# A change to a kernel

A Trainium2 kernel in Tile for eight cores. Each change is traced through the code before it is run; then its result is given, and at the end why.

## The inputs

From the reference program:

~~~python
kernel_name = 'mk_prb_d1_jaxref_r4_2c641e'
~~~

The reference program's inputs, by name, type and shape, before any split over the cores:

~~~text
L0_attn_x: bfloat16 [4, 2048, 256]
L0_attn_Wq: bfloat16 [256, 256]
L0_attn_bq: bfloat16 [256]
L0_attn_Wk: bfloat16 [256, 256]
L0_attn_bk: bfloat16 [256]
L0_attn_Wv: bfloat16 [256, 256]
L0_attn_bv: bfloat16 [256]
L0_ffn_g1: bfloat16 [256]
L0_ffn_Wq: bfloat16 [256, 256]
L0_ffn_Wdkv: bfloat16 [256, 128]
L0_ffn_Wuk: bfloat16 [128, 256]
L0_ffn_Wuv: bfloat16 [128, 256]
L0_ffn_Wo: bfloat16 [256, 256]
L0_ffn_g2: bfloat16 [256]
L0_ffn_gate_w: bfloat16 [256, 8]
L0_ffn_w1: bfloat16 [8, 256, 512]
L0_ffn_w2: bfloat16 [8, 512, 256]
~~~

## The kernel

This version passes the check below. Lines that stand in the diff are not repeated here, as marked.

~~~python
import contextlib
import ml_dtypes
import numpy as np
import concourse.bass as bass
from concourse import mybir
from concourse.kernels.custom_comms.mesh import tile_mesh_allgather_device
BF = mybir.dt.bfloat16
FP = mybir.dt.float32
HF = mybir.dt.float16
U32 = mybir.dt.uint32
ACT = mybir.ActivationFunctionType
OP = mybir.AluOpType
AX = mybir.AxisListType
CEN = 67.0
def input_shard_spec():
    return {"L0_attn_x": (("core_a", "core_b"), None, None)}
def _tables():
    r = np.arange(64)
    pm = np.zeros((2, 128, 64), np.float32)
    for h in range(2):
        pm[h, :64] = r[:, None] <= r[None, :]
        pm[h, 64:] = r[:, None] <= r[None, :] - (1 - h)
    pm = pm.astype(ml_dtypes.bfloat16)
    sm = np.zeros((2, 128, 2, 2, 64), np.float32)
    n = np.arange(128)
    for h in range(2):
        for kb in range(2):
            key = 64 * kb + r
            sm[h, :, kb, 0] = key[None, :] <= n[:, None]
            sm[h, :, kb, 1] = key[None, :] <= n[:, None] - (1 - h)
    sm = ((sm - 1.0) * 30000.0).reshape(2, 128, 256).astype(np.float16)
    p = np.arange(128)
    same = p[:, None] // 16 == p[None, :] // 16
    ch = np.zeros((128, 280), np.float16)
    ch[:, 0:128] = np.eye(128)
    ch[:, 128:256] = same
    ch[:, 256:272] = p[:, None] % 16 == np.arange(16)[None, :]
    ch[:, 272:280] = p[:, None] // 16 == np.arange(8)[None, :]
    cf = np.zeros((128, 9), np.float32)
    cf[16::32, 0] = 1.0
    cf[17::32, 0] = 1.0
    cf[:, 1:9] = np.arange(8)
    return pm, sm, ch, cf
class K:
    pass
def kernel(tc, ins, outs):
    nc = tc.nc
    out = outs[0]
    x = ins["L0_attn_x"]
    pm_np, sm_np, ch_np, cf_np = _tables()
    pid = nc.partition_id()
    h = pid % 2
    oh = 1 - h
    with contextlib.ExitStack() as es:
        cst = es.enter_context(tc.sbuf_pool(name="cst", bufs=1))
        per = es.enter_context(tc.sbuf_pool(name="per", bufs=1))
        wk = es.enter_context(tc.sbuf_pool(name="wk", bufs=2))
        lp = es.enter_context(tc.sbuf_pool(name="lp", bufs=1))
        ps_s = es.enter_context(tc.psum_pool(name="ps_s", bufs=2))
        ps_a = es.enter_context(tc.psum_pool(name="ps_a", bufs=1))
        ps_m = es.enter_context(tc.psum_pool(name="ps_m", bufs=3))
        dr = es.enter_context(tc.tile_pool(name="dr", bufs=1, space=bass.MemoryType.DRAM))
        def misc(shape, dt=FP):
            return ps_m.tile(shape, dt, name="m", tag="m")
        xv = x.rearrange("o (p n two) d -> n (o p) two d", n=128, two=2)
        xr = per.tile([128, 8, 256], BF, name="xr")
        xos = {}
        def load_x(G):
            xos[G] = wk.tile([128, 2, 256], BF, name="xo", tag="xo")
            for t_, e in ((xr[:, 2 * G:2 * G + 2], h), (xos[G][:], oh)):
                nc.sync.dma_start(out=t_, in_=xv[:, 2 * G:2 * G + 2, bass.ds(e, 1), :].rearrange("n p o d -> n p (o d)"))
        load_x(0)
        ch = cst.tile([128, 280], HF, name="ch")
        nc.scalar.dma_start(out=ch[:], in_=nc.inline_tensor(ch_np, name="c_ch")[:, :])
        ident, bt, delta, tsel = ch[:, 0:128], ch[:, 128:256], ch[:, 256:272], ch[:, 272:280]
        cf = cst.tile([128, 9], FP, name="cf")
        nc.scalar.dma_start(out=cf[:], in_=nc.inline_tensor(cf_np, name="c_cf")[:, :])
        kbias, iota8 = cf[:, 0:1], cf[:, 1:9]
        g1 = cst.tile([128, 2], BF, name="g1")
# ... lines 80 to 89 stand in the diff
        wuv = cst.tile([128, 256], BF, name="wuv")
        nc.scalar.dma_start(out=wuv[:], in_=ins["L0_ffn_Wuv"][:, :])
        pm = cst.tile([128, 64], BF, name="pm")
        pmd = nc.inline_tensor(pm_np, name="c_pm")
        nc.sync.dma_start(out=pm[:], in_=pmd[bass.ds(h, 1), :, :].rearrange("o p c -> (o p) c"))
        load_x(1)
        aw = {}
        ab = {}
        for s in "qkv":
            aw[s] = cst.tile([128, 2, 256], BF, name="aw" + s)
            nc.sync.dma_start(out=aw[s][:], in_=ins["L0_attn_W" + s].rearrange("(k p) d -> p k d", p=128))
            ab[s] = cst.tile([128, 2], BF, name="ab" + s)
            nc.sync.dma_start(out=ab[s][:], in_=ins["L0_attn_b" + s].rearrange("(k p) -> p k", p=128))
        wo = cst.tile([128, 2, 256], BF, name="wo")
        nc.sync.dma_start(out=wo[:], in_=ins["L0_ffn_Wo"].rearrange("(k p) d -> p k d", p=128))
        g2 = cst.tile([128, 2], BF, name="g2")
        nc.sync.dma_start(out=g2[:], in_=ins["L0_ffn_g2"].rearrange("(k p) -> p k", p=128))
        gw = cst.tile([128, 2, 8], BF, name="gw")
        nc.sync.dma_start(out=gw[:], in_=ins["L0_ffn_gate_w"].rearrange("(k p) d -> p k d", p=128))
        w1 = cst.tile([128, 8, 2, 512], BF, name="w1")
        w2 = cst.tile([128, 8, 4, 256], BF, name="w2")
        for e in range(8):
            nc.sync.dma_start(out=w1[:, e], in_=ins["L0_ffn_w1"][e].rearrange("(k p) d -> p k d", p=128))
            nc.sync.dma_start(out=w2[:, e], in_=ins["L0_ffn_w2"][e].rearrange("(k p) d -> p k d", p=128))
        neg = cst.tile([128, 8], FP, name="neg")
        nc.gpsimd.memset(neg[:], -0.5)
        wkp = cst.tile([128, 16, 32], BF, name="wkp")
        nc.vector.memset(wkp[:], 0.0)
        wqp = cst.tile([128, 2, 16, 32], BF, name="wqp")
        nc.gpsimd.memset(wqp[:], 0.0)
        amat = []
        for i in range(2):
            a = per.tile([128, 4, 4, 32], HF, name=f"amat{i}")
            nc.vector.memset(a[:], 0.0)
            nc.vector.memset(a[:, :, :, 17:18], -CEN)
# ... lines 125 to 132 stand in the diff
        nc.gpsimd.memset(va[:, :, :, 16:17], 1.0)
        g2f = cst.tile([128, 2], FP, name="g2f")
        nc.gpsimd.tensor_copy(g2f[:], g2[:])
# ... lines 136 to 162 stand in the diff
            mv = wk.tile([128, 4, 2], FP, name="mv", tag="mv")
            for i in range(4):
                st = wk.tile([128, 6], FP, name="st", tag="st")
                nc.vector.bn_stats(st[:], xs[i])
                nc.vector.bn_aggr(mv[:, i], st[:])
                if i % 2:
                    yield
            t = wk.tile([128, 2, 4], FP, name="t", tag="t")
            r = wk.tile([128, 2, 4], FP, name="r", tag="r")
            nb = wk.tile([128, 2, 4], FP, name="nb", tag="nb")
# ... lines 173 to 251 stand in the diff
        accs = {}
        def scores(G, s, ti, last, parts):
            ncol = sum(c for _, _, c in parts)
            ss = ps_s.tile([128, 2, 2, 256], FP, name="s", tag="s")
            pp = wk.tile([128, 2, 2, 256], BF, name="pp", tag="pp", bufs=4)
# ... lines 257 to 263 stand in the diff
            for kb, q0, c in parts:
                if kb >= 4 * G:
                    nc.gpsimd.tensor_tensor(out=pp[:, :, :, o:o + 64].rearrange("p a b c -> p (a b) c"), in0=pp[:, :, :, o:o + 64].rearrange("p a b c -> p (a b) c"), in1=pm[:, None, :].to_broadcast([128, 4, 64]), op=OP.mult)
                o += c
            return pp
        def values(G, s, ti, last, parts, pp):
            if ti == 0:
                acc = ps_a.tile([128, 2, 2, 2, 17], FP, name="acc", tag="acc")
                accs[0] = acc
                nc.tensor.matmul(acc[:].rearrange("p a b c d -> p (a b c d)"), lhsT=ident, rhs=zero[:], start=True, stop=False, skip_group_check=True)
            acc = accs[0]
            o = 0
            for kb, q0, c in parts:
                q = q0
                while q < 256:
                    qe = (q // 128 + 1) * 128
                    m = qe - q
                    for b in range(2):
                        for jj in range(2):
                            nc.tensor.matmul(acc[128 - m:128, q // 128, b, jj, :], lhsT=pp[:, b, jj, o + q - q0:o + qe - q0], rhs=va[:, kb, 4 * s + 2 * b + jj, :], start=False, stop=last, skip_group_check=True)
                    q = qe
                o += c
            if last:
                att = atts[G]
                rv = rl[:, G, s, :].rearrange("p (x j) -> p x j", x=2)
                av = acc[:].rearrange("p x b j d -> p x (b j) d")
                nc.vector.reciprocal(rv, av[:, :, :, 16])
                nc.vector.tensor_tensor(att[:, :, 64 * s:64 * s + 64].rearrange("p x (j d) -> p x j d", j=4), av[:, :, :, 0:16], rv.unsqueeze(3).to_broadcast([128, 2, 4, 16]), op=OP.mult)
        def flush(n):
            while len(pend) > n:
                values(*pend.pop(0))
        def mla(G):
            atts[G] = wk.tile([128, 2, 256], HF, name="att", tag="att", bufs=3)
            units = [[(kb, 0, 256)] for kb in range(4 * G)]
            units += [[(4 * G, 0, 256)], [(4 * G + 1, 64, 192), (4 * G + 3, 192, 64)], [(4 * G + 2, 128, 128)]]
            for s in range(4):
# ... lines 300 to 305 stand in the diff
        L = K()
        L.q8 = [lp.tile([128, 16, 32], HF, name=f"q8{i}") for i in range(2)]
        L.k8 = [lp.tile([128, 16, 32], HF, name=f"k8{i}") for i in range(2)]
        L.bds = [{s: lp.tile([128, 8, 16, 32], HF, name=f"bd{s}{i}") for s in "qkv"} for i in range(2)]
        L.dd = {s: dr.tile([256, 1024], HF, name="d" + s) for s in "qkv"}
        L.src = {s: L.dd[s][:].rearrange("(j d) t -> j d t" if s == "v" else "(i d) t -> d i t", d=16) for s in "qkv"}
        L.R = lp.tile([128, 16, 128], HF, name="R")
        def l0_clear():
            for i in range(2):
                for s in "qkv":
                    for t in range(0, 8, 2):
                        nc.gpsimd.memset(L.bds[i][s][:, t:t + 2].rearrange("p a b c -> p (a b c)").bitcast(FP), 0.0)
                        yield
        def l0_proj(G):
            xnT = wk.tile([128, 2, 256], HF, name="xnT", tag="xnT", bufs=1)
            pt = misc([128, 2, 2, 128], HF)
# ... lines 322 to 328 stand in the diff
                pq = misc([128, 2, 256])
# ... lines 330 to 336 stand in the diff
            for t in range(8):
                for s in "qkv":
                    src = L.src[s][:, :, 128 * t + 32 * qt:128 * t + 32 * qt + 32]
# ... lines 340 to 369 stand in the diff
            dn = misc([8, 512])
            nc.tensor.matmul(dn[:], lhsT=tselb[:], rhs=pt8[:].rearrange("p a b -> p (a b)"), start=True, stop=True)
# ... lines 372 to 384 stand in the diff
                pt = misc([128, 8, 128], HF)
                for i in range(8):
                    nc.tensor.transpose(pt[:, i, :], L.R[:, 8 * hh + i, :], ident)
                for i in range(8):
                    ii = 8 * hh + i
                    nc.vector.tensor_tensor(l0[:, :, 16 * ii:16 * ii + 16], pt[:, i, :].rearrange("p (t d) -> p t d", d=16), rd[:, ii, :].unsqueeze(2).to_broadcast([128, 8, 16]), op=OP.mult)
                    if i % 2:
                        yield
        ov = out.rearrange("b (p n two) d -> b n two p d", n=128, two=2)
        def moe(G):
# ... lines 395 to 456 stand in the diff
                for bb in range(2):
                    for m in range(4):
                        nc.tensor.matmul(py[:, bb, :], lhsT=hs[:, m, 128 * bb:128 * bb + 128], rhs=w2[:, e, m, :], start=(m == 0), stop=(m == 3))
                for bb in range(2):
                    nc.vector.scalar_tensor_tensor(out=ya[:, bb], in0=py[:, bb, :], scalar=comb[:, bb, e:e + 1], in1=ya[:, bb], op0=OP.mult, op1=OP.add)
            prev = None
            for e in range(8):
                hs = wk.tile([128, 4, 256], HF, name="hs", tag="hs")
                for m2 in range(2):
                    ph = misc([128, 2, 256])
                    for mm in range(2):
                        m = 2 * m2 + mm
                        for k in range(2):
                            nc.tensor.matmul(ph[:, mm], lhsT=w1[:, e, k, 128 * m:128 * m + 128], rhs=tT[:, k, :], start=(k == 0), stop=(k == 1))
                    th = wk.tile([128, 2, 256], HF, name="th", tag="th")
                    nc.scalar.activation(th[:], ph[:], ACT.Tanh, scale=0.5)
                    nc.vector.scalar_tensor_tensor(out=hs[:, 2 * m2:2 * m2 + 2, :], in0=th[:], scalar=1.0, in1=ph[:], op0=OP.add, op1=OP.mult)
                    yield
# ... lines 475 to 487 stand in the diff
                    pass
        def chain(*gens):
            for g in gens:
                yield from g
        def drive(main, nmain, back, nback):
            done, i, live = 0, 0, True
            for _ in main:
                i += 1
                while live and done * nmain < i * nback:
                    live = next(back, 1) is None
                    done += 1
            while live:
# ... lines 500 to 515 stand in the diff
            while la or lb:
                if la and (not lb or i * nb <= j * na):
                    la = next(a, 1) is None
                    i += 1
                else:
                    lb = next(b, 1) is None
# ... lines 522 to 534 stand in the diff
~~~

## The check

Each version is built for the chip and then run in the instruction-level simulator with its race detector on. The run must end, and the outputs must be finite and agree with the reference within bounds. A version can fail by a data race, a semaphore race, a deadlock, NaN or inf, wrong values, a read of memory that it has not written, or a refusal by the build. The simulator fills memory that was never written with NaN and refuses most reads of bytes that still belong to an earlier tile. Tile gives a tile its slot at its first write; tiles of one tag take their slots in the order in which the code first writes them, while other ready work may be reordered; a deadlock over slots is found when the kernel is built. The race detector takes semaphore waits and drains, with what follows from them, as order. Queue order serves between TensorE's matmuls and transposes, except in the row-tile case below; on another engine it does not order a compute instruction's write after an earlier compute instruction's read, whatever the distance. It also counts as data races, when nothing orders them, two engines on one PSUM bank and 32-partition quadrant, reads included; two matmuls from different row tiles of one tiling mode into one bank and quadrant; and two Pool instructions in which different Q7 cores both read or both write the same 16 partitions, the cores being counted from each operand's start partition. A wait on an engine's compute instruction covers its earlier compute instructions. Most reads of SBUF or PSUM bytes last written under another tensor's name are refused, padding included.

## Change 1, to the kernel above

~~~diff
--- before.py
+++ after.py
@@ -80,10 +80,11 @@
         nc.scalar.dma_start(out=g1[:], in_=ins["L0_ffn_g1"].rearrange("(k p) -> p k", p=128))
         wd = cst.tile([128, 2, 128], BF, name="wd")
         nc.scalar.dma_start(out=wd[:], in_=ins["L0_ffn_Wdkv"].rearrange("(k p) d -> p k d", p=128))
-        wq = cst.tile([128, 2, 256], BF, name="wq")
-        nc.scalar.dma_start(out=wq[:], in_=ins["L0_ffn_Wq"].rearrange("(k p) d -> p k d", p=128))
-        wuk = cst.tile([128, 256], BF, name="wuk")
-        nc.scalar.dma_start(out=wuk[:], in_=ins["L0_ffn_Wuk"][:, :])
+        wtmp = wk.tile([128, 3, 256], BF, name="wtmp", tag="ev", bufs=1)
+        wq = wtmp[:, 0:2]
+        nc.scalar.dma_start(out=wq, in_=ins["L0_ffn_Wq"].rearrange("(k p) d -> p k d", p=128))
+        wuk = wtmp[:, 2]
+        nc.scalar.dma_start(out=wuk, in_=ins["L0_ffn_Wuk"][:, :])
         sm = cst.tile([128, 256], HF, name="sm")
         smd = nc.inline_tensor(sm_np, name="c_sm")
         nc.sync.dma_start(out=sm[:], in_=smd[bass.ds(h, 1), :, :].rearrange("o p c -> (o p) c"))
@@ -125,8 +126,8 @@
             amat.append(a)
         g1f = cst.tile([128, 2], FP, name="g1f")
         nc.vector.tensor_copy(g1f[:], g1[:])
-        nc.vector.tensor_copy(wkp[:, :, 0:16], wuk[:].rearrange("p (h d) -> p h d", d=16))
-        nc.gpsimd.tensor_copy(wqp[:, :, :, 0:16], wq[:].rearrange("p k (h d) -> p k h d", d=16))
+        nc.vector.tensor_copy(wkp[:, :, 0:16], wuk.rearrange("p (h d) -> p h d", d=16))
+        nc.gpsimd.tensor_copy(wqp[:, :, :, 0:16], wq.rearrange("p k (h d) -> p k h d", d=16))
         zero = cst.tile([128, 136], HF, name="zero")
         nc.gpsimd.memset(zero[:], 0.0)
         va = per.tile([128, 16, 16, 17], HF, name="va")
@@ -136,27 +137,32 @@
         abf = cst.tile([128, 3, 2], FP, name="abf")
         for i, s in enumerate("qkv"):
             nc.gpsimd.tensor_copy(abf[:, i, :], ab[s][:])
+        abq = cst.tile([128, 2], FP, name="abq")
+        nc.gpsimd.tensor_scalar(abq[:], abf[:, 0, :], 0.25, None, op0=OP.mult)
         btb = cst.tile([128, 128], BF, name="btb")
         nc.gpsimd.tensor_copy(btb[:], bt)
         tselb = cst.tile([128, 8], BF, name="tselb")
         nc.gpsimd.tensor_copy(tselb[:], tsel)
         xn = per.tile([128, 8, 256], HF, name="xn")
         kT = per.tile([128, 4, 16, 128], HF, name="kT")
-        qz = [per.tile([128, 2, 4, 256], HF, name=f"qz{i}") for i in range(3)]
-        for i in range(3):
-            nc.gpsimd.memset(qz[i][:], 0.0)
-        def setup(G):
-            ev = [0]
-            def evac(out, in_, scale=None, bias=None):
-                ev[0] += 1
-                if G == 0 and ev[0] % 2 == 0:
+        qz = [per.tile([128, 4, 4, 256], HF, name=f"qz{i}") for i in range(2)]
+        for i in range(2):
+            (nc.vector if i == 0 else nc.gpsimd).memset(qz[i][:].rearrange("p a b c -> p (a b c)").bitcast(FP), 0.0)
+        S = [K() for _ in range(4)]
+        def evac(eng, out, in_, scale=None, bias=None):
+            if eng == "a":
+                if scale is None and bias is None:
+                    nc.scalar.copy(out, in_)
+                else:
                     nc.scalar.activation(out, in_, ACT.Identity, bias=0.0 if bias is None else bias, scale=1.0 if scale is None else scale)
-                elif scale is not None:
-                    nc.vector.tensor_scalar(out, in_, scale, None, op0=OP.mult)
-                elif bias is not None:
-                    nc.vector.tensor_scalar(out, in_, bias, None, op0=OP.add)
-                else:
-                    nc.vector.tensor_copy(out, in_)
+            elif scale is not None:
+                nc.vector.tensor_scalar(out, in_, scale, None, op0=OP.mult)
+            elif bias is not None:
+                nc.vector.tensor_scalar(out, in_, bias, None, op0=OP.add)
+            else:
+                nc.vector.tensor_copy(out, in_)
+        def norm(G):
+            o = S[G]
             if G in (1, 2):
                 load_x(G + 1)
             xs = [xr[:, 2 * G], xr[:, 2 * G + 1], xos[G][:, 0], xos[G][:, 1]]
@@ -173,79 +179,97 @@
             nc.vector.tensor_scalar(t[:, 0], mv[:, :, 1], 1.0 + 1e-6, 1e-11, op0=OP.mult, op1=OP.add)
             nc.vector.tensor_scalar(t[:, 1], mv[:, :, 1], 1e-5, None, op0=OP.add)
             nc.gpsimd.tensor_tensor(out=r[:].rearrange("p a b -> p (a b)"), in0=t[:].rearrange("p a b -> p (a b)"), in1=neg[:], op=OP.pow)
+            yield
             for a in range(2):
                 nc.vector.scalar_tensor_tensor(out=nb[:, a], in0=mv[:, :, 0], scalar=-1.0, in1=r[:, a], op0=OP.mult, op1=OP.mult)
+            us = []
+            for i in range(4):
+                u = wk.tile([128, 256], HF, name="u", tag="u", bufs=4)
+                eng = nc.gpsimd if (G or i == 3) else nc.vector
+                eng.tensor_scalar(u[:], xs[i], r[:, 0, i:i + 1], nb[:, 0, i:i + 1], op0=OP.mult, op1=OP.add)
+                us.append(u)
+            for p in range(2):
+                nc.gpsimd.tensor_scalar(xn[:, 2 * G + p], xr[:, 2 * G + p, :], r[:, 1, p:p + 1], nb[:, 1, p:p + 1], op0=OP.mult, op1=OP.add)
+            yield
+            yield
             pt = misc([128, 2, 4, 128], HF)
             for i in range(4):
-                u = wk.tile([128, 256], HF, name="u", tag="u", bufs=4)
-                (nc.vector if G == 0 else nc.gpsimd).tensor_scalar(u[:], xs[i], r[:, 0, i:i + 1], nb[:, 0, i:i + 1], op0=OP.mult, op1=OP.add)
                 for k in range(2):
-                    nc.tensor.transpose(pt[:, k, i, :], u[:, 128 * k:128 * k + 128], ident)
-            hT = wk.tile([128, 2, 512], HF, name="hT", tag="hT", bufs=1)
+                    nc.tensor.transpose(pt[:, k, i, :], us[i][:, 128 * k:128 * k + 128], ident)
+            o.hT = wk.tile([128, 2, 512], HF, name="hT", tag="hT", bufs=1)
             for k in range(2):
-                evac(hT[:, k], pt[:, k].rearrange("p a b -> p (a b)"), scale=g1f[:, k:k + 1])
-            yield
-            cT = wk.tile([128, 4, 2, 64], HF, name="cT", tag="cT")
+                evac("da"[k], o.hT[:, k], pt[:, k].rearrange("p a b -> p (a b)"), scale=g1f[:, k:k + 1])
+            yield
+        def setup(G):
+            hT = S[G].hT
+            cT = wk.tile([128, 4, 2, 64], HF, name="cT", tag="cT", bufs=1)
+            qT = wk.tile([128, 4, 256], HF, name="qT", tag="qT", bufs=1)
             pc = misc([128, 512])
             for k in range(2):
                 nc.tensor.matmul(pc[:], lhsT=wd[:, k, :], rhs=hT[:, k], start=(k == 0), stop=(k == 1))
-            evac(cT[:].rearrange("p a o c -> p o a c"), pc[:].rearrange("p (o a c) -> p o a c", o=2, c=64))
-            yield
-            qT = wk.tile([128, 4, 256], HF, name="qT", tag="qT", bufs=1)
+            evac("d", cT[:].rearrange("p a o c -> p o a c"), pc[:].rearrange("p (o a c) -> p o a c", o=2, c=64))
             for g2_ in range(2):
                 pq = misc([128, 2, 256])
                 for gg in range(2):
                     g = 2 * g2_ + gg
                     for k in range(2):
                         nc.tensor.matmul(pq[:, gg], lhsT=wqp[:, k, 4 * g:4 * g + 4, :].rearrange("p a c -> p (a c)"), rhs=hT[:, k, 0:256], start=(k == 0), stop=(k == 1))
-                evac(qT[:, 2 * g2_:2 * g2_ + 2, :], pq[:], scale=0.25)
+                evac("ad"[g2_], qT[:, 2 * g2_:2 * g2_ + 2, :], pq[:], scale=0.25)
                 yield
             for g in range(4):
                 pk = misc([128, 512])
                 nc.tensor.matmul(pk[:], lhsT=wkp[:, 4 * g:4 * g + 4, :].rearrange("p a c -> p (a c)"), rhs=cT[:].rearrange("p a o c -> p (a o c)"), start=True, stop=True)
-                evac(kT[:, g, 4 * G:4 * G + 4, :].rearrange("p a c -> p (a c)"), pk[:], bias=kbias)
-                yield
-            for p in (2 * G, 2 * G + 1):
+                evac("ad"[g % 2], kT[:, g, 4 * G:4 * G + 4, :].rearrange("p a c -> p (a c)"), pk[:], bias=kbias)
+                yield
+            def sample(p, j):
                 a = amat[p % 2]
-                for j in range(4):
-                    best = None
-                    nk = 2 if p == 0 else 1
-                    for kb in range(nk):
-                        ss = misc([128, 4, 128])
-                        if p == 0:
-                            nc.tensor.matmul(ss[:], lhsT=ident, rhs=sm[:, None, 128 * kb:128 * kb + 128].to_broadcast([128, 4, 128]), start=True, stop=False, skip_group_check=True)
-                        for g in range(4):
-                            nc.tensor.matmul(ss[:, g], lhsT=qT[32 * j:32 * j + 18, g, 128 * (p % 2):128 * (p % 2) + 128], rhs=kT[32 * j:32 * j + 18, g, kb, :], start=(p != 0), stop=True, skip_group_check=True)
-                        if nk == 1:
-                            nc.vector.tensor_reduce(out=a[:, :, j, 16], in_=ss[:], axis=AX.X, op=OP.max, negate=True)
+                best = None
+                for kb in range(2 if p == 0 else 1):
+                    ss = misc([128, 4, 128])
+                    if p == 0:
+                        nc.tensor.matmul(ss[:], lhsT=ident, rhs=sm[:, None, 128 * kb:128 * kb + 128].to_broadcast([128, 4, 128]), start=True, stop=False, skip_group_check=True)
+                    for g in range(4):
+                        nc.tensor.matmul(ss[:, g], lhsT=qT[32 * j:32 * j + 18, g, 128 * (p % 2):128 * (p % 2) + 128], rhs=kT[32 * j:32 * j + 18, g, kb, :], start=(p != 0), stop=True, skip_group_check=True)
+                    if p:
+                        nc.vector.tensor_reduce(out=a[:, :, j, 16], in_=ss[:], axis=AX.X, op=OP.max, negate=True)
+                    else:
+                        rm = wk.tile([128, 4], FP, name="rm", tag="rm", bufs=4)
+                        nc.vector.tensor_reduce(out=rm[:], in_=ss[:], axis=AX.X, op=OP.max, negate=True)
+                        if best is None:
+                            best = rm
                         else:
-                            rm = wk.tile([128, 4], FP, name="rm", tag="rm", bufs=4)
-                            nc.vector.tensor_reduce(out=rm[:], in_=ss[:], axis=AX.X, op=OP.max, negate=True)
-                            if best is None:
-                                best = rm
-                            else:
-                                nc.vector.tensor_tensor(a[:, :, j, 16], best[:], rm[:], op=OP.min)
-                    yield
+                            nc.vector.tensor_tensor(a[:, :, j, 16], best[:], rm[:], op=OP.min)
+            def augment(p):
                 pa = misc([128, 4, 128])
                 for g in range(4):
-                    nc.tensor.matmul(pa[:, g, :], lhsT=a[:, g].rearrange("p a c -> p (a c)"), rhs=ident, start=True, stop=True)
+                    nc.tensor.matmul(pa[:, g, :], lhsT=amat[p % 2][:, g].rearrange("p a c -> p (a c)"), rhs=ident, start=True, stop=True)
                 qp = qT[:, :, 128 * (p % 2):128 * (p % 2) + 128]
                 nc.vector.tensor_tensor(qp, qp, pa[:], op=OP.add)
-                yield
-            for j in range(4):
-                nc.sync.dma_start(out=qz[G % 3][32 * j:32 * j + 32, j % 2], in_=qT[32 * j:32 * j + 32])
-            yield
-            for k2 in range(2):
+            def value(k2):
                 pv = misc([128, 2, 256])
                 for kk in range(2):
                     nc.tensor.matmul(pv[:, kk], lhsT=cT[:, 2 * k2 + kk].rearrange("p o c -> p (o c)"), rhs=wuv[:], start=True, stop=True)
                 kb = 4 * G + 2 * k2
-                evac(va[:, kb:kb + 2, :, 0:16], pv[:].rearrange("p k (h d) -> p k h d", d=16))
-                yield
-            for p in range(2):
-                nc.gpsimd.tensor_scalar(xn[:, 2 * G + p], xr[:, 2 * G + p, :], r[:, 1, p:p + 1], nb[:, 1, p:p + 1], op0=OP.mult, op1=OP.add)
-            yield
-            yield from l0_proj(G)
+                evac("a", va[:, kb:kb + 2, :, 0:16], pv[:].rearrange("p k (h d) -> p k h d", d=16))
+            for j in range(4):
+                sample(2 * G, j)
+                yield
+            value(0)
+            yield
+            for j in range(4):
+                sample(2 * G + 1, j)
+                if j == 0:
+                    augment(2 * G)
+                yield
+            value(1)
+            yield
+            augment(2 * G + 1)
+            S[G].qT = qT
+            yield
+        def publish(G):
+            for j in range(4):
+                nc.sync.dma_start(out=qz[G % 2][32 * j:32 * j + 32, j], in_=S[G].qT[32 * j:32 * j + 32])
+            yield
         rl = per.tile([128, 4, 4, 8], FP, name="rl")
         atts = {}
         pend = []
@@ -257,7 +281,8 @@
             o = 0
             for kb, q0, c in parts:
                 for b in range(2):
-                    nc.tensor.matmul(ss[:, b, :, o:o + c], lhsT=kT[64 * b:64 * b + 64, s, kb, :], rhs=qz[G % 3][64 * b:64 * b + 64, :, s, q0:256], start=True, stop=True, skip_group_check=True)
+                    w = slice(64 * b, 64 * b + 64) if G == 3 else slice(0, 128)
+                    nc.tensor.matmul(ss[:, b, :, o:o + c], lhsT=kT[w, s, kb, :], rhs=qz[G % 2][w, 2 * b:2 * b + 2, s, q0:256], start=True, stop=True, skip_group_check=True)
                 o += c
             nc.scalar.activation(pp[:, :, :, :ncol], ss[:, :, :, :ncol], ACT.Exp)
             o = 0
@@ -300,6 +325,7 @@
                 for ti, parts in enumerate(units):
                     a = (G, s, ti, ti == len(units) - 1, parts)
                     pend.append(a + (scores(*a),))
+                    yield
                     flush(2)
                     yield
         l0 = per.tile([128, 8, 256], HF, name="l0")
@@ -322,7 +348,8 @@
             for ii in range(2):
                 for k in range(2):
                     nc.tensor.transpose(pt[:, k, ii, :], xn[:, 2 * G + ii, 128 * k:128 * k + 128], ident)
-            nc.vector.tensor_copy(xnT[:], pt[:].rearrange("p k a b -> p k (a b)"))
+            evac("a", xnT[:], pt[:].rearrange("p k a b -> p k (a b)"))
+            yield
             yield
             for i, s in enumerate("qkv"):
                 sb = wk.tile([128, 2, 256], HF, name="sb", tag="sb")
@@ -330,7 +357,10 @@
                 for m in range(2):
                     for k in range(2):
                         nc.tensor.matmul(pq[:, m], lhsT=aw[s][:, k, 128 * m:128 * m + 128], rhs=xnT[:, k], start=(k == 0), stop=(k == 1))
-                    nc.vector.tensor_scalar(sb[:, m], pq[:, m], abf[:, i, m:m + 1], 0.25 if s == "q" else 1.0, op0=OP.add, op1=OP.mult)
+                    if m == 0:
+                        nc.vector.tensor_scalar(sb[:, m], pq[:, m], abf[:, i, m:m + 1], 0.25 if s == "q" else 1.0, op0=OP.add, op1=OP.mult)
+                    else:
+                        nc.scalar.activation(sb[:, m], pq[:, m], ACT.Identity, bias=(abq if s == "q" else abf[:, i])[:, m:m + 1], scale=0.25 if s == "q" else 1.0)
                 nc.sync.dma_start(out=L.dd[s][:].rearrange("(m p) t -> p m t", p=128)[:, :, 256 * G:256 * G + 256], in_=sb[:])
                 yield
         def l0_fetch(qt):
@@ -340,30 +370,31 @@
                     nc.sync.dma_start(out=L.bds[qt % 2][s][16 * t:16 * t + 16, t], in_=src)
                     if s != "v":
                         nc.sync.dma_start(out=(L.q8 if s == "q" else L.k8)[qt % 2][16 * t:16 * t + 16], in_=src)
-        def l0_quarter(qt):
-            bds, q8, k8 = L.bds[qt % 2], L.q8[qt % 2], L.k8[qt % 2]
-            def block(s, gi):
-                return bds[s][:, :, :, gi].rearrange("p a b -> p (a b)")
-            def sweep(o, w, r, **kw):
-                for gi in range(32):
-                    nc.tensor.matmul(o[:, gi, :], lhsT=block(w, gi), rhs=r(gi), stop=True, skip_group_check=True, **kw)
-                    if gi % 8 == 7:
-                        yield
+        Q = [K() for _ in range(4)]
+        def sweep(qt, o, s, r, **kw):
+            for gi in range(32):
+                nc.tensor.matmul(o[:, gi, :], lhsT=L.bds[qt % 2][s][:, :, :, gi].rearrange("p a b -> p (a b)"), rhs=r(gi), stop=True, skip_group_check=True, **kw)
+                if gi % 8 == 7:
+                    yield
+        def l0_max(qt):
             s8 = misc([128, 32, 16])
-            yield from sweep(s8, "q", lambda gi: k8[:, :, gi], start=True)
+            yield from sweep(qt, s8, "q", lambda gi: L.k8[qt % 2][:, :, gi], start=True)
             nm = wk.tile([128, 32], FP, name="nm", tag="nm")
             nc.vector.tensor_reduce(out=nm[:], in_=s8[:], axis=AX.X, op=OP.max, negate=True)
-            md = wk.tile([128, 32, 16], HF, name="md", tag="md")
-            nc.vector.tensor_tensor(md[:], nm[:].unsqueeze(2).to_broadcast([128, 32, 16]), delta[:, None, :].to_broadcast([128, 32, 16]), op=OP.mult)
-            yield
+            Q[qt].md = wk.tile([128, 32, 16], HF, name="md", tag="md")
+            nc.vector.tensor_tensor(Q[qt].md[:], nm[:].unsqueeze(2).to_broadcast([128, 32, 16]), delta[:, None, :].to_broadcast([128, 32, 16]), op=OP.mult)
+            yield
+        def l0_exp(qt):
             st8 = misc([128, 32, 16])
-            nc.tensor.matmul(st8[:].rearrange("p a b -> p (a b)"), lhsT=bt, rhs=md[:].rearrange("p a b -> p (a b)"), start=True, stop=False, skip_group_check=True)
-            yield from sweep(st8, "k", lambda gi: q8[:, :, gi], start=False)
-            pt8 = wk.tile([128, 32, 16], BF, name="pt8", tag="pt8")
-            nc.scalar.activation(pt8[:], st8[:], ACT.Exp)
-            yield
+            nc.tensor.matmul(st8[:].rearrange("p a b -> p (a b)"), lhsT=bt, rhs=Q[qt].md[:].rearrange("p a b -> p (a b)"), start=True, stop=False, skip_group_check=True)
+            yield from sweep(qt, st8, "k", lambda gi: L.q8[qt % 2][:, :, gi], start=False)
+            Q[qt].pt8 = wk.tile([128, 32, 16], BF, name="pt8", tag="pt8")
+            nc.scalar.activation(Q[qt].pt8[:], st8[:], ACT.Exp)
+            yield
+        def l0_out(qt):
+            pt8 = Q[qt].pt8
             o8 = misc([128, 32, 16])
-            yield from sweep(o8, "v", lambda gi: pt8[:, gi, :], start=True)
+            yield from sweep(qt, o8, "v", lambda gi: pt8[:, gi, :], start=True)
             nc.vector.tensor_copy(L.R[:, :, 32 * qt:32 * qt + 32].rearrange("p i g -> p g i"), o8[:])
             if qt % 2 == 0:
                 L.dn = wk.tile([8, 16, 64], HF, name="dn", tag="hT", bufs=1)
@@ -372,13 +403,13 @@
             o = 32 * (qt % 2)
             nc.scalar.copy(L.dn[:, :, o:o + 32].rearrange("p i g -> p g i"), dn[:].rearrange("p (g i) -> p g i", i=16))
             yield
-            if qt % 2:
-                h0 = 32 * (qt - 1)
-                pd = misc([128, 16, 8], HF)
-                for i in range(16):
-                    nc.tensor.transpose(pd[h0:h0 + 64, i, :], L.dn[:, i, :], ident[0:8, 0:8])
-                nc.vector.reciprocal(rd[h0:h0 + 64], pd[h0:h0 + 64])
-                yield
+        def l0_recip(qt):
+            h0 = 32 * (qt - 1)
+            pd = misc([128, 16, 8], HF)
+            for i in range(16):
+                nc.tensor.transpose(pd[h0:h0 + 64, i, :], L.dn[:, i, :], ident[0:8, 0:8])
+            nc.vector.reciprocal(rd[h0:h0 + 64], pd[h0:h0 + 64])
+            yield
         rd = per.tile([128, 16, 8], FP, name="rd")
         def l0_finish():
             for hh in range(2):
@@ -395,62 +426,77 @@
             att = atts[G]
             tT = wk.tile([128, 2, 256], HF, name="tT", tag="tT")
             ya = wk.tile([128, 2, 256], FP, name="ya", tag="ya")
-            yo = wk.tile([128, 2, 256], BF, name="yo", tag="yo")
             comb = wk.tile([128, 2, 8], FP, name="comb", tag="comb")
+            aTs, x2s, rqs, u2s = [], [], [], []
             for bb in range(2):
-                p = 2 * G + bb
                 pt = misc([128, 2, 128], HF)
                 for k in range(2):
                     nc.tensor.transpose(pt[:, k, :], att[:, bb, 128 * k:128 * k + 128], ident)
                 aT = wk.tile([128, 2, 128], HF, name="aT", tag="aT")
-                nc.vector.tensor_copy(aT[:], pt[:])
-                yield
+                evac("da"[bb], aT[:], pt[:])
+                aTs.append(aT)
+            yield
+            for bb in range(2):
+                p = 2 * G + bb
                 pw = misc([128, 256])
                 for k in range(2):
-                    nc.tensor.matmul(pw[:], lhsT=aT[:, k, :], rhs=wo[:, k, :], start=(k == 0), stop=(k == 1))
+                    nc.tensor.matmul(pw[:], lhsT=aTs[bb][:, k, :], rhs=wo[:, k, :], start=(k == 0), stop=(k == 1))
                 x2 = wk.tile([128, 256], FP, name="x2", tag="x2")
                 nc.vector.tensor_tensor(x2[:], pw[:], xn[:, p], op=OP.add)
+                x2s.append(x2)
+            yield
+            ms = wk.tile([128, 2], FP, name="ms", tag="ms")
+            rq = wk.tile([128, 2], FP, name="rq", tag="rq")
+            mv = wk.tile([128, 2, 2], FP, name="mv2", tag="mv2")
+            for bb in range(2):
                 st = wk.tile([128, 6], FP, name="st2", tag="st2")
-                mv = wk.tile([128, 2], FP, name="mv2", tag="mv2")
-                nc.vector.bn_stats(st[:], x2[:])
-                nc.vector.bn_aggr(mv[:], st[:])
-                ms = wk.tile([128, 1], FP, name="ms", tag="ms")
-                rq = wk.tile([128, 1], FP, name="rq", tag="rq")
-                nc.vector.tensor_tensor(ms[:], mv[:, 0:1], mv[:, 0:1], op=OP.mult)
-                nc.vector.scalar_tensor_tensor(out=ms[:], in0=ms[:], scalar=1e-6, in1=mv[:, 1:2], op0=OP.add, op1=OP.add)
-                yield
-                nc.gpsimd.tensor_tensor(out=rq[:], in0=ms[:], in1=neg[:, 0:1], op=OP.pow)
+                nc.vector.bn_stats(st[:], x2s[bb][:])
+                nc.vector.bn_aggr(mv[:, bb], st[:])
+            nc.vector.tensor_tensor(ms[:], mv[:, :, 0], mv[:, :, 0], op=OP.mult)
+            nc.vector.scalar_tensor_tensor(out=ms[:], in0=ms[:], scalar=1e-6, in1=mv[:, :, 1], op0=OP.add, op1=OP.add)
+            nc.gpsimd.tensor_tensor(out=rq[:], in0=ms[:], in1=neg[:, 0:2], op=OP.pow)
+            for bb in range(2):
+                nc.gpsimd.tensor_tensor(out=ya[:, bb], in0=x2s[bb][:], in1=xr[:, 2 * G + bb, :], op=OP.add)
+            yield
+            yield
+            for bb in range(2):
                 u2 = wk.tile([128, 256], HF, name="u2", tag="u2")
-                nc.vector.tensor_scalar(u2[:], x2[:], rq[:], None, op0=OP.mult)
-                pt2 = misc([128, 2, 128], HF)
+                nc.vector.tensor_scalar(u2[:], x2s[bb][:], rq[:, bb:bb + 1], None, op0=OP.mult)
+                u2s.append(u2)
+            yield
+            pt2 = misc([128, 2, 2, 128], HF)
+            for bb in range(2):
                 for k in range(2):
-                    nc.tensor.transpose(pt2[:, k, :], u2[:, 128 * k:128 * k + 128], ident)
-                for k in range(2):
-                    nc.vector.tensor_scalar(tT[:, k, 128 * bb:128 * bb + 128], pt2[:, k, :], g2f[:, k:k + 1], None, op0=OP.mult)
-                yield
-                pl = misc([128, 8])
-                for k in range(2):
-                    nc.tensor.matmul(pl[:], lhsT=tT[:, k, 128 * bb:128 * bb + 128], rhs=gw[:, k, :], start=(k == 0), stop=(k == 1))
-                lg = wk.tile([128, 8], FP, name="lg", tag="lg")
+                    nc.tensor.transpose(pt2[:, k, bb, :], u2s[bb][:, 128 * k:128 * k + 128], ident)
+            for k in range(2):
+                evac("ad"[k], tT[:, k, :], pt2[:, k].rearrange("p a b -> p (a b)"), scale=g2f[:, k:k + 1])
+            yield
+            def route():
+                pl = misc([128, 2, 8])
+                for bb in range(2):
+                    for k in range(2):
+                        nc.tensor.matmul(pl[:, bb], lhsT=tT[:, k, 128 * bb:128 * bb + 128], rhs=gw[:, k, :], start=(k == 0), stop=(k == 1))
+                lg = wk.tile([128, 2, 8], FP, name="lg", tag="lg")
                 nc.vector.tensor_copy(lg[:], pl[:])
-                mx = wk.tile([128, 8], FP, name="mx", tag="mx")
-                nc.vector.max(mx[:], lg[:])
-                ix = wk.tile([128, 8], U32, name="ix", tag="ix")
-                nc.vector.max_index(ix[:], mx[:], lg[:])
-                yield
-                ixf = wk.tile([128, 2], FP, name="ixf", tag="ixf")
-                nc.vector.tensor_copy(ixf[:], ix[:, 0:2])
-                e2 = wk.tile([128, 4], FP, name="e2", tag="e2")
-                nc.vector.tensor_tensor(e2[:, 0:1], mx[:, 1:2], mx[:, 0:1], op=OP.subtract)
-                nc.scalar.activation(e2[:, 0:1], e2[:, 0:1], ACT.Exp)
-                nc.vector.tensor_scalar(e2[:, 1:2], e2[:, 0:1], 2.0, 2.0, op0=OP.mult, op1=OP.add)
-                nc.vector.reciprocal(e2[:, 2:3], e2[:, 1:2])
-                nc.vector.tensor_tensor(e2[:, 3:4], e2[:, 0:1], e2[:, 2:3], op=OP.mult)
+                mx = wk.tile([128, 2, 8], FP, name="mx", tag="mx")
+                ix = wk.tile([128, 2, 8], U32, name="ix", tag="ix")
+                for bb in range(2):
+                    nc.vector.max(mx[:, bb], lg[:, bb])
+                    nc.vector.max_index(ix[:, bb], mx[:, bb], lg[:, bb])
+                ixf = wk.tile([128, 2, 2], FP, name="ixf", tag="ixf")
+                nc.vector.tensor_copy(ixf[:], ix[:, :, 0:2])
+                e2 = wk.tile([128, 4, 2], FP, name="e2", tag="e2")
+                nc.vector.tensor_tensor(e2[:, 0], mx[:, :, 1], mx[:, :, 0], op=OP.subtract)
+                nc.scalar.activation(e2[:, 0], e2[:, 0], ACT.Exp)
+                yield
+                nc.vector.tensor_scalar(e2[:, 1], e2[:, 0], 2.0, 2.0, op0=OP.mult, op1=OP.add)
+                nc.vector.reciprocal(e2[:, 2], e2[:, 1])
+                nc.vector.tensor_tensor(e2[:, 3], e2[:, 0], e2[:, 2], op=OP.mult)
                 cb = wk.tile([128, 2, 8], FP, name="cb", tag="cb")
-                for r in range(2):
-                    nc.vector.tensor_scalar(cb[:, r], iota8, ixf[:, r:r + 1], e2[:, 2 + r:3 + r], op0=OP.is_equal, op1=OP.mult)
-                nc.vector.tensor_tensor(comb[:, bb], cb[:, 0], cb[:, 1], op=OP.add)
-                nc.gpsimd.tensor_tensor(out=ya[:, bb], in0=x2[:], in1=xr[:, p, :], op=OP.add)
+                for bb in range(2):
+                    for r in range(2):
+                        nc.vector.tensor_scalar(cb[:, r], iota8, ixf[:, bb, r:r + 1], e2[:, 2 + r, bb:bb + 1], op0=OP.is_equal, op1=OP.mult)
+                    nc.vector.tensor_tensor(comb[:, bb], cb[:, 0], cb[:, 1], op=OP.add)
                 yield
             def down(e, hs):
                 py = misc([128, 2, 256])
@@ -475,13 +521,19 @@
                 if prev is not None:
                     down(*prev)
                     yield
+                else:
+                    yield from route()
                 prev = (e, hs)
             down(*prev)
-            nc.vector.tensor_tensor(yo[:], ya[:], l0[:, 2 * G:2 * G + 2], op=OP.add)
+            S[G].ya = ya
+        def gather(G):
+            yo = wk.tile([128, 2, 256], BF, name="yo", tag="yo", bufs=1)
+            nc.vector.tensor_tensor(yo[:], S[G].ya[:], l0[:, 2 * G:2 * G + 2], op=OP.add)
             ev = wk.tile([128, 8, 512], BF, name="ev", tag="ev", bufs=1)
             tile_mesh_allgather_device(tc, ev[:], yo[:].rearrange("p a d -> p (a d)"), "R p f -> S p R f", replica_groups=[list(range(8))])
             for r in range(8):
                 nc.sync.dma_start(out=ov[r // 2, :, r % 2, 2 * G:2 * G + 2, :], in_=ev[:, r, :].rearrange("q (p d) -> q p d", d=256))
+            yield
         def run(*gens):
             for g in gens:
                 for _ in g:
@@ -500,16 +552,16 @@
                 live = next(back, 1) is None
                 done += 1
             print("steps", i, nmain, done, nback)
-        def l0_all():
-            l0_fetch(0)
-            l0_fetch(1)
-            yield
-            for qt in range(4):
-                yield from l0_quarter(qt)
-                if qt < 2:
-                    l0_fetch(qt + 2)
-                    yield
-            yield from l0_finish()
+        def pause(n):
+            for _ in range(n):
+                yield
+        def l0_half(a):
+            for f in (l0_max, l0_exp, l0_out):
+                for qt in (a, a + 1):
+                    yield from f(qt)
+                    if f is l0_out and a == 0:
+                        l0_fetch(qt + 2)
+            yield from l0_recip(a + 1)
         def mix(a, na, b, nb):
             i = j = 0
             la = lb = True
@@ -522,13 +574,19 @@
                     j += 1
                 yield
             print("mix", i, na, j, nb)
+        def late():
+            l0_fetch(0)
+            l0_fetch(1)
+            yield
         ET = mybir.EngineType
-        run(setup(0))
+        run(norm(0))
         with tc.manual_schedule(engines={ET.PE, ET.Activation, ET.DVE, ET.Pool}):
-            drive(mla(0), 12, setup(1), 29)
-            drive(mla(1), 28, chain(l0_clear(), setup(2), setup(3)), 81)
-            drive(mla(2), 44, mix(l0_all(), 75, moe(0), 34), 109)
+            run(mix(chain(setup(0), publish(0)), 19, norm(1), 7))
+            drive(mla(0), 24, mix(chain(l0_proj(0), setup(1), publish(1), l0_proj(1)), 29, norm(2), 7), 37)
+            drive(mla(1), 56, mix(chain(setup(2), publish(2), l0_proj(2), setup(3), l0_proj(3), late()), 47, chain(norm(3), l0_clear()), 31), 79)
+            run(publish(3))
+            drive(mla(2), 88, mix(chain(l0_half(0), pause(10), l0_half(2), l0_finish()), 81, moe(0), 32), 114)
             flush(0)
-            drive(mla(3), 60, chain(moe(1), moe(2)), 67)
+            drive(mla(3), 120, chain(gather(0), moe(1), gather(1), moe(2), gather(2)), 65)
             flush(0)
-            run(moe(3))
+            run(chain(moe(3), gather(3)))
~~~

### Trace

1. Hunks in order.
   - `wq`/`wuk` become views of `wtmp`, tag "ev".
   - `abq` is new. `qz` goes from three buffers to two of `[128, 4, 4, 256]`. `evac` takes an engine letter.
   - `setup` splits into `norm`, `setup` and `publish`, with `cT` at bufs=1.
   - `scores` gets the row slice `w`. `mla` gets one more yield.
   - `l0_proj` shares work with ScalarE. `l0_quarter` is split in four.
   - `moe` is batched over `bb`, with a `route` generator. `gather` is separate, with `yo` at bufs=1.
   - The driver at the end is new.

2. `wtmp`: do its readers finish before `ev` takes the slot? Both DMAs fill all 3x256 columns. The readers are the two `tensor_copy` lines into `wkp` and `wqp`, written long before `gather(0)`. The tile is 1536 bytes in an 8192-byte slot. `ev` is a later tile of the tag, so its slot waits for those copies, just as the second `ev` waited for the first in the older code.

3. Space, in bytes per partition, rounded up to 32.
   - cst: `w1` and `w2` 32768, `aw` 3072, `wqp` 2048, `wkp` 1024, `wo` 1024, the rest 3232; together 43168.
   - per: `xr` 4096, `amat` 2048, `va` 8704, `xn` 4096, `kT` 16384, `qz` 2x8192, `rl` 512, `l0` (HF) 4096, `rd` 512; together 56832.
   - lp: `q8` and `k8` 4096, `bds` 49152, `R` 4096; together 57344.
   - wk: `pp` 8192, `ev` 8192, `ya` 4096, `hs` 4096, `att` 3072; ten at 2048 (`xo`, `u`, `qT`, `hT`, `sb`, `md`, `pt8`, `tT`, `x2`, `th`); five at 1024 (`cT`, `xnT`, `yo`, `aT`, `u2`); small ones 1728; together 54976.
   - Total 212320. The Trainium skill gives about 208 KiB usable. It fits with about 500 to spare, and the older version sums to 211584.

4. `qz`: are the unwritten planes finite and zero? The memset covers all 4096 HF as 2048 FP. `publish` writes rows 32j..32j+31 of plane j only. With `w = slice(0, 128)` and b=0, planes 0 and 1 are nonzero only on rows 0..31 and 32..63, so each head gets its own product. `kT` rows past 16 hold zero plus `kbias`, all finite. For G=3, rows 64b..64b+63 meet planes 2b and 2b+1. The two row tiles write `ss[:, 0]` and `ss[:, 1]`, 2048 bytes each, hence separate banks.

5. Is two `qz` buffers enough? `publish(2)` writes `qz[0]` inside `drive(mla(1), ...)`, after all of `mla(0)`'s scores have been issued. `publish(3)` writes `qz[1]` after `mla(1)` ends; pending `values` calls do not read `qz`. `publish(1)` writes `qz[1]` while `mla(0)` reads `qz[0]`. Each write follows its old readers in program order, so Tile can add the wait.

6. Can `hT`, bufs=1, deadlock under fixed order? A new `hT` is written in `norm`'s sixth step (j=5).
   - First mix: b runs at j=5 only when 7i > 95, i >= 14. `setup(0)` reads `hT` in its first two steps.
   - `mla(0)`: 7i > 145, i >= 21. `l0_proj(0)` takes 5 steps, so `setup(1)` reads in steps 6 and 7.
   - `mla(1)`: 31i > 235, i >= 8. `setup(2)` reads in steps 1 and 2. `setup(3)` starts at i=23, which needs 713 <= 47j, j >= 16, so `norm(3)` is done.
   - The later `L.dn` tiles of the tag come after `setup(3)`, and `l0_recip(1)` comes before the second `L.dn`.

7. `late()` must follow every `l0_clear` memset, or the blocks are wiped after the fetch. `setup` yields 17 times, `publish` 1, `l0_proj` 5, so `late` runs at i=45. That needs 1395 <= 47j, so j >= 30. `norm(3)` gives 6 yields and `l0_clear` 24, so exactly the last memset has been issued. This is tight, but it holds.

8. Other slots in fixed order.
   - `pp`: pend reaches three at the new yield, with four buffers.
   - `u`: four live, four buffers.
   - `qT` and `cT`: one `setup` at a time, with `publish(G)` before the next.
   - `md` and `pt8`: two quarters live per half, two buffers.
   - `x2`, `aT` and `u2`: two each.
   - "m", three slots: a sweep holds one across yields and `moe` or `setup` holds one only within a step.
   - PSUM is 4+1+3 = 8 banks.

9. Two engines now read one bank, as in `pq[:, 0]` on VectorE and `pq[:, 1]` on ScalarE, and `pt` in `norm` and `pt2` in `moe`. Is that a collision? The pairs lie in one tile, and Tile serializes same-bank accesses of two engines within a tensor. PE writing m=1 beside the VectorE read of m=0 falls under the same rule.

10. `setup` body. `augment(2G)` changes `qT` columns 0..127, while `sample(2G+1, j)` reads 128..255. `amat[0]` and `amat[1]` are separate, and every column j is set before its `augment`. For p=0 two `rm` tiles meet in `OP.min`, as before. `value` reads `cT` before the next `setup`. `abq` is 0.25 times the bias, so scale 0.25 gives (pq+b)/4.

11. Layer 0. `l0_fetch(qt + 2)` follows `l0_out(qt)`, the last reader of `bds[qt % 2]`; `q8` and `k8` were read earlier. `l0_recip(1)` covers rows 0..63 and `l0_recip(3)` rows 64..127, before `l0_finish`.

12. `moe`. Is `comb` ready for `down(0)`? `route` runs to its end in the e=0 trip; `down(0)` is in e=1. `pl` holds two groups in one bank, the first finished before the second's start, so cleared bits lose nothing. `e2[:, 2]` is 1/(2+2e) and `e2[:, 3]` is e times that. The scalars are `[128, 1]` FP. Pool writes `ya` before any `down`. Pool touches no PSUM.

13. `gather(0)` runs after `l0_finish` and `moe(0)`, as `drive` drains `back`. `moe(1)` and `moe(2)` read `att` after `flush(0)`. With `yo` at one buffer, the second `yo` write waits on the first gather's read, which depends only on earlier work on the peers. The internals of `tile_mesh_allgather_device` are not printed; its call is unchanged.

14. New names: `S`, `Q`, `evac` and `abq` are bound before their first call. `S[G].hT`, `S[G].qT` and `S[G].ya` are each set before use, by steps 5, 6 and 13.

15. Weighing: no fault was found. The riskiest new access is the fetch into `bds` against the clears, closed by `mix`'s `i * nb <= j * na` with 47 and 31. Space is tight at about 500 bytes. The forecast is a pass.

Verdict before the run: it passes the check (chance of passing: 87 in 100).

### Result

The version passed the check.

## Why change 1 passed

A near version read memory that it had not written, or went out of bounds:

~~~text
concourse.bass_interp.WorkerFailure: Worker process crashed during simulation: 1 (exit code 1), 2 (exit code 1), 3 (exit code 1), 4 (exit code 1), 5 (exit code 1), 6 (exit code 1), 7 (exit code 1), 8 (exit code 1)
Worker 1 raised RuntimeError: Attempt to read data for sbuf tensor l0_223 (id: 46) accessed memory that's partially uninitialized
(The other workers' errors are in this exception's `raised`, and on stderr.)
~~~

From that version to this one (the hunks that bear on the fault; 2 others are left out):

~~~diff
--- before.py
+++ after.py
@@ -524,9 +526,13 @@
                 prev = (e, hs)
             down(*prev)
-            nc.vector.tensor_tensor(yo[:], ya[:], l0[:, 2 * G:2 * G + 2], op=OP.add)
+            S[G].ya = ya
+        def gather(G):
+            yo = wk.tile([128, 2, 256], BF, name="yo", tag="yo", bufs=1)
+            nc.vector.tensor_tensor(yo[:], S[G].ya[:], l0[:, 2 * G:2 * G + 2], op=OP.add)
             ev = wk.tile([128, 8, 512], BF, name="ev", tag="ev", bufs=1)
             tile_mesh_allgather_device(tc, ev[:], yo[:].rearrange("p a d -> p (a d)"), "R p f -> S p R f", replica_groups=[list(range(8))])
             for r in range(8):
                 nc.sync.dma_start(out=ov[r // 2, :, r % 2, 2 * G:2 * G + 2, :], in_=ev[:, r, :].rearrange("q (p d) -> q p d", d=256))
+            yield
         def run(*gens):
             for g in gens:
@@ -576,10 +582,11 @@
         run(norm(0))
         with tc.manual_schedule(engines={ET.PE, ET.Activation, ET.DVE, ET.Pool}):
-            run(mix(setup(0), 18, norm(1), 7))
-            drive(mla(0), 24, mix(chain(l0_proj(0), setup(1), l0_proj(1)), 28, norm(2), 7), 36)
-            drive(mla(1), 56, mix(chain(setup(2), l0_proj(2), setup(3), l0_proj(3), late()), 46, chain(norm(3), l0_clear()), 31), 78)
+            run(mix(chain(setup(0), publish(0)), 19, norm(1), 7))
+            drive(mla(0), 24, mix(chain(l0_proj(0), setup(1), publish(1), l0_proj(1)), 29, norm(2), 7), 37)
+            drive(mla(1), 56, mix(chain(setup(2), publish(2), l0_proj(2), setup(3), l0_proj(3), late()), 47, chain(norm(3), l0_clear()), 31), 79)
+            run(publish(3))
             drive(mla(2), 88, mix(chain(l0_half(0), pause(10), l0_half(2), l0_finish()), 81, moe(0), 32), 114)
             flush(0)
-            drive(mla(3), 120, chain(moe(1), moe(2)), 63)
+            drive(mla(3), 120, chain(gather(0), moe(1), gather(1), moe(2), gather(2)), 65)
             flush(0)
-            run(moe(3))
+            run(chain(moe(3), gather(3)))
~~~

The easiest place to break was the first read of `l0`. In the near version the last step of `moe(0)` did `nc.vector.tensor_tensor(yo[:], ya[:], l0[:, 2 * G:2 * G + 2], op=OP.add)`, and `mix(..., 81, moe(0), 32)` ran it beside the chain ending in `l0_finish()`.

That step is the 32nd, so j=31: `mix` gives it the turn once 32i > 31*81 = 2511, at i=79. The chain yields 62 times for the halves and 10 in `pause(10)`, so calls 73 to 80 write the eight pairs of 16-column groups. After 79 calls, columns 224 to 255 had not been issued. The add stands before that write in the code, so it is not a dependent of it. The message names `l0_223` as "partially uninitialized", which fits; the columns are a recount.

Here `gather(0)` holds the add and starts the chain given to `drive(mla(3), 120, ...)`. The previous `drive(mla(2), ...)` drains its back work, so all of `l0` is written earlier in the code and the add waits for it. The rule comes from the check: no read of bytes not yet written.

The trace in hindsight. The forecast was right. Step 13 decided it: `gather(0)` runs after `l0_finish` because `drive` drains `back`. It gives the order but does not say that the protected bytes are `l0`'s, and step 15 ranks the `bds` fetch as riskiest instead. That place is also tight: 45*31 = 1395 needs j=30, and `norm(3)` plus `l0_clear` give 6+24. The space sum of 212320 and the older 211584 recount as printed. Step 13's account of the gather rests on the unprinted body of `tile_mesh_allgather_device`, and step 9 on Tile's bank tracking. The pass settles the slot and space doubts; a chip run is not run.

To carry over. When generators are interleaved by step ratios, count the calls made before each consumer's turn and compare them with the call that issues the producer's last write. A reader placed in code before its writer gets no wait from Tile.
